# A change to a kernel

A Trainium2 kernel in raw Bass. Each change is traced through the code before it is run; then its result is given, and at the end why.

## The inputs

From the reference program:

~~~python
kernel_name = 'mk_adaln_d1_jaxref_r8_d61b3a'
_drawn_inputs = setup_inputs
def setup_inputs(seed: int=0):
    np.random.seed(seed)
    _w = jnp.asarray
    def _L0_attn_setup():
        import jax, jax.numpy as jnp
        import numpy as np
        INFTY_APPROX = 1e+30
        ROTARY_BASE = 10000.0
        ATTN_SCALE = 1.0 / 128.0
        def rope(x):
            T, D = (x.shape[-2], x.shape[-1])
            half = D // 2
            pos = jnp.arange(T, dtype=jnp.float32)[:, None]
            freqs = jnp.power(ROTARY_BASE, -jnp.arange(half, dtype=jnp.float32) / half)[None, :]
            rad = pos * freqs
            cos = jnp.cos(rad).astype(x.dtype)
            sin = jnp.sin(rad).astype(x.dtype)
            even, odd = jnp.split(x, 2, axis=-1)
            r_even = even * cos - odd * sin
            r_odd = even * sin + odd * cos
            return jnp.concatenate([r_even, r_odd], axis=-1)
        key = jax.random.key(seed)
        ks = jax.random.split(key, 5)
        B, T, M, H, D = (2, 256, 256, 16, 128)
        stddev = M ** (-0.5)
        return {'x': jax.random.normal(ks[0], (B, T, M), dtype=jnp.float32), 'wq': stddev * jax.random.normal(ks[1], (M, H, D), dtype=jnp.float32), 'wk': stddev * jax.random.normal(ks[2], (M, H, D), dtype=jnp.float32), 'wv': stddev * jax.random.normal(ks[3], (M, H, D), dtype=jnp.float32), 'wo': stddev * jax.random.normal(ks[4], (H, D, M), dtype=jnp.float32)}
    _L0_attn_in = _L0_attn_setup()
    def _L0_ffn_setup():
        import jax, jax.numpy as jnp
        import numpy as np
        B, S, H, E, K, I = (2, 128, 256, 32, 8, 96)
        key = jax.random.key(seed)
        ks = jax.random.split(key, 5)
        scaled = lambda k, shp, fan: jax.random.normal(k, shp, jnp.float32) * fan ** (-0.5)
        return {'hidden_states': jax.random.normal(ks[0], (B, S, H), jnp.float32), 'router_w': scaled(ks[1], (E, H), H), 'w_gate': scaled(ks[2], (E, H, I), H), 'w_up': scaled(ks[3], (E, H, I), H), 'w_down': scaled(ks[4], (E, I, H), I)}
    _L0_ffn_in = _L0_ffn_setup()
    _L0_c = _w((lambda *s: np.random.randn(*s).astype(np.float32) * 0.05)(4, 256))
    _L0_wmod = _w((lambda *s: np.random.randn(*s).astype(np.float32) * 0.05)(256, 6 * 256) * 256 ** (-0.5))
    _d = {'L0_attn_x': _L0_attn_in['x'], 'L0_attn_wq': _L0_attn_in['wq'], 'L0_attn_wk': _L0_attn_in['wk'], 'L0_attn_wv': _L0_attn_in['wv'], 'L0_attn_wo': _L0_attn_in['wo'], 'L0_ffn_router_w': _L0_ffn_in['router_w'], 'L0_ffn_w_gate': _L0_ffn_in['w_gate'], 'L0_ffn_w_up': _L0_ffn_in['w_up'], 'L0_ffn_w_down': _L0_ffn_in['w_down'], 'L0_c': _L0_c, 'L0_wmod': _L0_wmod}
    _x0 = _d['L0_attn_x']
    _d['L0_attn_x'] = jax.random.normal(jax.random.fold_in(jax.random.key(seed), 1), (4, 512, 256), dtype=_x0.dtype)
    del _x0
    return _d
def setup_inputs(seed=0):
    import zlib
    import numpy as np
    out = dict(_drawn_inputs(seed))
    spreads = {}
    factors = {'L0_attn_wq': 7.871, 'L0_attn_wk': 7.798}
    for name, (base, spread) in spreads.items():
        noise = np.random.default_rng([zlib.crc32(name.encode()), seed]).standard_normal(out[name].shape)
        drawn = base * np.exp(spread * noise) if base else spread * noise
        out[name] = jnp.asarray(drawn.astype(out[name].dtype))
    for name, factor in factors.items():
        out[name] = (out[name] * factor).astype(out[name].dtype)
    return out
~~~

## The kernel

This version passes the check below. Parts that the changes do not touch are left out, as marked.

~~~python
import numpy as np
import concourse.bass as bass
from concourse import mybir
from contextlib import ExitStack
F32 = mybir.dt.float32
F32R = mybir.dt.float32r
BF16 = mybir.dt.bfloat16
ALU = mybir.AluOpType
ACT = mybir.ActivationFunctionType
AX = mybir.AxisListType
P = 128
B, T, M = 4, 512, 256
H, D = 16, 128
E, I, TOPK = 32, 96, 8
N = B * T
NT = N // P
TB = T // P
C = M // P
HEADS = B * H
PAIRS = H // 2
PER_PAIR = 2 * B
LOOPS = PAIRS - 1
FIRST = 3
CH = E * I // P
STEPS = CH * B
GROUP = 3
PER_GROUP = GROUP * B
GROUPS = CH // GROUP
FIRST_STEP = PER_GROUP + 3
EPS = 1e-5
KS = 3 * E
QB = [3, 2, 1, 0]
SA, CA, GA, SB_, CB, GB = range(6)
Y_CREDIT = 4
ADD_CREDIT = 1
def build(nc, x, xT, cT, wmod, rwT, rope, ident, identb, maskb, selb, wqk, wv, wo, wgu, wd, outT):
    ctx = ExitStack()
    with ctx:
        def sb(name, shape, dt=F32):
            return ctx.enter_context(nc.sbuf_tensor(name, shape, dt))
        def sem(name):
            return ctx.enter_context(nc.semaphore(name))
        accT = sb("accT", [P, C, N])
# ... lines 44 to 61 left out
        h_f = sb("h_f", [P, 4, T])
# ... lines 63 to 66 left out
        def ab(name, shape, dt=F32):
            return att.enter_context(nc.sbuf_tensor(name, shape, dt))
# ... lines 69 to 108 left out
        sil = sb("sil", [P, 2, T])
        silw = sb("silw", [P, 2, T])
        hv = sb("hv", [P, 2, T])
        hv_hi = sb("hv_hi", [P, 2, T], F32R)
        hv_lo = sb("hv_lo", [P, 2, T], F32R)
        PS = ctx.enter_context(nc.psum_tensor("PS", [P, 8, T], F32))
# ... lines 115 to 127 left out
        ld_sel = sem("ld_sel")
# ... lines 129 to 142 left out
        h_ready = sem("h_ready")
        h_hi = sem("h_hi")
        h_lo = sem("h_lo")
# ... lines 146 to 171 left out
        x1_measured = sem("x1_measured")
        x1_copied = sem("x1_copied")
# ... lines 174 to 181 left out
        wlo_e = sem("wlo_e")
        g_done = sem("g_done")
        wb_done = sem("wb_done")
        u_done = sem("u_done")
        down_done = sem("down_done")
        sil_done = sem("sil_done")
        silw_done = sem("silw_done")
        hv_done = sem("hv_done")
        hv_hi_done = sem("hv_hi_done")
        hv_lo_done = sem("hv_lo_done")
        y_added = sem("y_added")
        block = ctx.enter_context(nc.Block())
        def reach(eng, s, v):
            if not isinstance(v, int) or v > 0:
                eng.wait_ge(s, v)
        def place(s):
            return (s % GROUP, s // GROUP) if s < PER_GROUP else ((s // B) % GROUP, s % B)
        def x1_bank(u):
            return (0, 1, 0, 1, 2, 3, 6, 7)[u]
        def h2_bank(i):
            return (0, 1, 4, 5, 5, 5, 5, 5)[i]
        def cols(b):
            return slice(b * T, (b + 1) * T)
# ... lines 205 to 247 left out
        def _(pe):
# ... lines 249 to 252 left out
            def modulation(q0, q1):
# ... lines 254 to 257 left out
                last.then_inc(mod_done, 1)
            def turn_h(i, bank):
                b, c = divmod(i % (B * C), C)
                pe.wait_ge(normed_x, NT * (i // (B * C)) + (b + 1) * TB)
                for t in range(TB):
                    last = nc.tensor.transpose(PS[:, bank, t * P:(t + 1) * P],
                                               xn[:, b * TB + t, c * P:(c + 1) * P], id_f[:, :])
                last.then_inc(ln_turned, 1)
            def turn_x1(u):
                for i in range(2 * u, 2 * u + 2):
                    for c in range(C):
                        o = (i % 2) * M + c * P
                        last = nc.tensor.transpose(PS[:, x1_bank(u), o:o + P], accT[:, c, i * P:(i + 1) * P], id_f[:, :])
                last.then_inc(x1_turned, 1)
# ... lines 272 to 303 left out
            def head(base, s, last_heads=False):
                m = base + s
                par = s % 2
                def score(o):
                    qb = QB[o]
                    w = max(qb + 1, 2) * P
                    if o == 0:
                        pe.wait_ge(rot_lo_done, m * 2 + 2)
                    reach(pe, exped, m * 4 + (o - 1) if not isinstance(m, int) or m * 4 + o - 1 > 0 else 0)
                    q = slice(qb * P, (qb + 1) * P)
                    mm3(Sp[:, o % 2, 0:w], rot_hi[:, par, 0, q], rot_lo[:, par, 0, q],
                        rot_hi[:, par, 1, 0:w], rot_lo[:, par, 1, 0:w], 0, 2)
                    nc.tensor.matmul(Sp[:, o % 2, q], id_b[:, :], mask_b[:, :],
                                     start=False, stop=True).then_inc(scored, 1)
# ... lines 318 to 328 left out
                def qk(k):
                    if not more:
                        return
                    if k == 0 and nxt < 2:
                        pe.wait_ge(wlo_qk, base // 4 + ((s + 1) // 4 + nj + 1) if isinstance(base, int)
                                   else pair * 2 + ((s + 1) // PER_PAIR * 2 + nj + 1))
                    if k == 0 and nj == 0 and isinstance(m, int) and m < PER_PAIR and nb > 0:
                        pe.wait_ge(h_lo, (nb + 1) * C)
                    pe.wait_ge(roped, m * 2 + (k + 1))
                    proj_qk(nj, nb, k)
                pair = base_pair[0]
                if s in (1, 2) and isinstance(m, int):
                    i = (s + 1) * C
                    pe.wait_ge(v_out, s + 2)
                    turn_h(i, 7)
                qk(0)
                score(0)
                if s in (1, 2) and isinstance(m, int):
                    pe.wait_ge(h_ready, i + 1)
                    turn_h(i + 1, 7)
                if last_heads and s == HEADS - 1:
                    pe.wait_ge(added, HEADS - 4 + ADD_CREDIT)
                    pe.wait_ge(roped, 2 * HEADS)
                    turn_x1(0)
                    turn_x1(1)
                score(1)
                qk(1)
                score(2)
                if last_heads and s == HEADS - 1:
                    for u in range(2, 4):
                        pe.wait_ge(x1_measured, u - 1)
                        pe.wait_ge(x1_copied, u - 1)
                        turn_x1(u)
                if not isinstance(m, int) or m >= 1:
                    pe.wait_ge(pt_out, m * 4)
# ... lines 364 to 369 left out
                if not last_heads or s < HEADS - 2:
                    v = (s + 2) % PER_PAIR
                    if v == 0:
                        pe.wait_ge(wlo_v, (s + 2) // PER_PAIR + 1 if isinstance(base, int) else pair + ((s + 2) // PER_PAIR + 1))
                    if not isinstance(m, int) or m >= 3:
                        pe.wait_ge(added, m + (ADD_CREDIT - 2))
                    if isinstance(m, int) and m <= 2:
                        pe.wait_ge(h_lo, 2 * C)
                        pe.wait_ge(h_ready, (m + 2) * C)
                    if isinstance(m, int) and m == 2:
                        pe.wait_ge(h_lo, 3 * C)
                    pe.wait_ge(v_out, m + 2)
                    proj_v(v // 2, v % 2)
# ... lines 383 to 387 left out
                turn(3)
            def y_stage(y, s, pair, last_heads=False):
                if s % PER_PAIR == 0:
                    pe.wait_ge(wlo_o, s // PER_PAIR + 1 if isinstance(y, int) else pair + (s // PER_PAIR + 1))
                pe.wait_ge(ao_lo_done, y + (2 - s % 2))
                pe.wait_ge(added, y + ADD_CREDIT)
                pe.wait_ge(v_out, min(y + 5, HEADS) if isinstance(y, int) else y + 5)
                proj_o((s // 2) % 2, s % 2)
            base_pair = [0]
            pe.sem_inc(projected, Y_CREDIT)
            pe.wait_ge(h_lo, C)
            pe.wait_ge(wlo_qk, 1)
            proj_qk(0, 0, 0)
            proj_qk(0, 0, 1)
            for i in range(C, 2 * C):
                pe.wait_ge(h_ready, i - 1)
                turn_h(i, 4 + i % 2)
            pe.wait_ge(wlo_v, 1)
# ... lines 406 to 409 left out
            proj_v(0, 1)
            pe.wait_ge(h_ready, 2 * C)
            pe.wait_ge(ld_mask, 32)
            for m in range(FIRST):
                head(0, m)
            pe.wait_ge(h_lo, B * C)
            with pe.Fori(0, LOOPS) as p:
                base_pair[0] = p
# ... lines 418 to 432 left out
            def logits(half):
                pe.wait_ge(h2_ready, 2 * C * (half + 1))
                pe.wait_ge(ld_router, 16)
                for i in range(NT // 2):
                    tok = slice((half * NT // 2 + i) * P, (half * NT // 2 + i + 1) * P)
                    for c in range(C):
                        last = nc.tensor.matmul(PS[:, 5, i * E:(i + 1) * E], h2_f[:, c, tok], rw_sb[:, c, :],
                                                start=(c == 0), stop=(c == C - 1))
                last.then_inc(logits_done, 1)
            def turn_w(half):
                pe.wait_ge(w_split, half + 1)
                wps = PS[:, 5, :].bitcast(BF16)
                for i in range(NT // 2):
                    last = nc.tensor.transpose(wps[0:KS, i * P:(i + 1) * P],
                                               w_b[:, half * NT // 2 + i].rearrange("p s e -> p (s e)"), id_b[:, :])
                last.then_inc(wT_done, 1)
# ... lines 449 to 453 left out
            logits(0)
            def gate_up(j, b, k, t):
                bank = (0 if k == 0 else 2) + t % 2
                for c in range(C):
                    last = mm3(PS[:, bank], gu_hi[:, j, c, k], gu_lo[:, j, c, k],
                               hT_hi[:, c, cols(b)], hT_lo[:, c, cols(b)], c, C)
                return last
# ... lines 461 to 465 left out
            def select(base, s, grp):
                t = base + s
                j, b = place(s)
                if isinstance(base, int):
                    chunk = j if s < PER_GROUP else s // B
                    sel = sel_b[:, chunk * P:(chunk + 1) * P]
                else:
                    sel = sel_b[:, bass.ds(grp * (GROUP * P) + (s // B) * P, P)]
                bank = 4 + s % 2 if s >= PER_GROUP else 4
                if s < PER_GROUP:
                    pe.wait_ge(wT_ready, b // 2 + 1)
                reach(pe, silw_done, t if s <= PER_GROUP else t - 1)
                nc.tensor.matmul(PS[:, bank], sel, wT_b[:, cols(b)], start=True, stop=True).then_inc(wb_done, 1)
            def step(base, s, grp):
                t = base + s
                j, b = place(s)
                if s >= PER_GROUP and b == 0:
                    pe.wait_ge(wlo_e, grp + (s // B + 1) if isinstance(base, int) else grp * GROUP + (s // B + 1))
                reach(pe, sil_done, t - 1)
                gate_up(j, b, 0, s).then_inc(g_done, 1)
                if s >= PER_GROUP:
                    select(base, s, grp)
                else:
                    after_gate(s)
                reach(pe, hv_done, t - 1)
                gate_up(j, b, 1, s).then_inc(u_done, 1)
                if s >= PER_GROUP:
                    down_stage(t - 1, s - 1)
            def down_stage(t, s):
                pe.wait_ge(hv_lo_done, t + 1)
                reach(pe, y_added, t)
                down(place(s)[0], s % 2)
            def turn_h2_late(i):
                reach(pe, h2_ready, i if i > 2 * C else 0)
                turn_h(B * C + i, h2_bank(i))
            def after_gate(t):
                if t == 2:
                    pe.wait_ge(wT_ready, 1)
                    turn_h2_late(4)
                if t == 3:
                    turn_h2_late(7)
                if t == 6:
                    turn_w(1)
            def after_up(t):
                if t == 2:
                    turn_h2_late(5)
            def after_down(t):
                if t == 2:
                    turn_h2_late(6)
                if t == 3:
                    logits(1)
            pe.wait_ge(h_lo, B * C + C)
            for t in range(2):
                pe.wait_ge(wlo_e, t + 1)
                pe.wait_ge(x1_copied, t + 5)
                step(0, t, 0)
            turn_w(0)
            pe.wait_ge(ld_sel, 16)
            select(0, 0, 0)
            select(0, 1, 0)
            pe.wait_ge(x1_copied, NT // 2)
            down_stage(0, 0)
            for t in range(2, PER_GROUP):
                if t == 2:
                    pe.wait_ge(wlo_e, GROUP)
                if t % GROUP == 0:
                    pe.wait_ge(h_lo, B * C + C * (t // GROUP + 1))
                step(0, t, 0)
                after_up(t)
                select(0, t, 0)
                down_stage(t - 1, t - 1)
                after_down(t)
            for t in range(PER_GROUP, FIRST_STEP):
                step(0, t, 0)
            with pe.Fori(0, GROUPS - 2) as g:
                for s in range(FIRST_STEP, FIRST_STEP + PER_GROUP):
                    step(g * PER_GROUP, s, g)
            for t in range(FIRST_STEP + (GROUPS - 2) * PER_GROUP, STEPS):
                step(0, t, 0)
            down_stage(STEPS - 1, STEPS - 1)
        @block.scalar
        def _(act):
# ... lines 548 to 561 left out
            def h_high(b):
                for c in range(C):
                    i = b * C + c
                    act.wait_ge(h_ready, i + 1)
                    nc.scalar.activation(hT_hi[:, c, cols(b)], h_f[:, i % 4], ACT.Copy).then_inc(h_hi, 1)
            def deviation(n, t0, t1):
                act.wait_ge(var_ready, n)
                nc.scalar.activation(std[:, t0:t1], std[:, t0:t1], ACT.Sqrt).then_inc(std_ready, 1)
# ... lines 570 to 576 left out
            def split_e(j, n, used):
                act.wait_ge(ld_e[j], n)
                reach(act, down_done, used)
                nc.scalar.activation(gu_hi[:, j], raw_gu[:, j], ACT.Copy)
                nc.scalar.activation(d_hi[:, j], raw_d[:, j], ACT.Copy).then_inc(whi_e, 1)
            def v_copy(v, s):
                act.wait_ge(v_done, v + 1)
                if not isinstance(v, int) or v >= 4:
                    act.wait_ge(pv_done, v - (2 + s % 2))
                nc.scalar.activation(vals[:, (s // 2) % 2, 2 * (s % 2):2 * (s % 2) + 2, :],
                                     VYp.rearrange("p (t d) -> p t d", t=2), ACT.Copy).then_inc(v_out, 1)
            def head(base, s, pair, last_heads=False):
                m = base + s
                par = s % 2
                def exp(o):
                    qb = QB[o]
                    w = (qb + 1) * P
                    act.wait_ge(maxed, m * 4 + (o + 1))
                    reach(act, turned, m * 4 + (o - 3) if not isinstance(m, int) or m > 0 else 0)
                    nc.scalar.activation(prob[:, qb, 0:w], Sp[:, o % 2, 0:w], ACT.Exp, bias=negmax[:, par, o:o + 1],
                                         accum_out=rowsum[:, par, o:o + 1]).then_inc(exped, 1)
# ... lines 598 to 626 left out
                if not isinstance(m, int) or m >= 1:
                    out_high(m - 1, s - 1)
                pt_copy(0)
                if last_heads and s == HEADS - 1:
                    copy_x1(2)
                    copy_x1(3)
                if not last_heads or s < HEADS - 2:
                    v_copy(m + 2, s + 2)
                exp(3)
                pt_copy(1)
                if more:
                    rot_high(m + 1, s + 1, 1)
                pt_copy(2)
                pt_copy(3)
                if last_heads and s == HEADS - 2:
                    act.wait_ge(qk_done, 2 * HEADS)
                    act.wait_ge(v_done, HEADS)
                    act.wait_ge(wlo_o, PAIRS)
                    split_e(0, 32, 0)
# ... lines 646 to 648 left out
            def copy_x1(u):
                act.wait_ge(x1_measured, u + 1)
                nc.scalar.activation(xn[:, 2 * u:2 * u + 2, :],
                                     PS[:, x1_bank(u)].rearrange("p (t m) -> p t m", t=2),
                                     ACT.Copy).then_inc(x1_copied, 1)
            def rot_high(h, s, k):
                act.wait_ge(rotated, h * 2 + (k + 1))
                reach(act, scored, h * 4 - 4 if not isinstance(h, int) or h > 1 else 0)
                nc.scalar.activation(rot_hi[:, s % 2, k], rot_f[:, k], ACT.Copy).then_inc(rot_hi_done, 1)
            def out_high(h, s):
                act.wait_ge(pv_done, h + 1)
                act.wait_ge(projected, h + (Y_CREDIT - 2 - s % 2))
                nc.scalar.activation(ao_hi[:, (s // 2) % 2, s % 2, :], Op, ACT.Copy).then_inc(ao_hi_done, 1)
# ... lines 662 to 664 left out
            v_copy(1, 1)
            h_high(1)
            for m in range(FIRST):
                head(0, m, 0)
            with act.Fori(0, LOOPS) as p:
                for s in range(FIRST, FIRST + PER_PAIR):
                    head(p * PER_PAIR, s, p)
            for s in range(FIRST + LOOPS * PER_PAIR, HEADS):
                head(0, s, 0, last_heads=True)
            deviation(3, 0, NT // 2)
            out_high(HEADS - 1, HEADS - 1)
            def modulate(i):
                b, c = divmod(i, C)
                act.wait_ge(ln_turned, B * C + i + 1)
                nc.scalar.activation(h2_f[:, c, cols(b)], PS[:, h2_bank(i)], ACT.Identity,
                                     bias=mod[:, SB_ * C + c, b:b + 1],
                                     scale=mod[:, CB * C + c, b:b + 1]).then_inc(h2_ready, 1)
            def high2(i):
                b, c = divmod(i, C)
                act.wait_ge(h2_ready, i + 1)
                nc.scalar.activation(hT_hi[:, c, cols(b)], h2_f[:, c, cols(b)], ACT.Copy).then_inc(h_hi, 1)
            def router_exp(half):
                act.wait_ge(shifted, half + 1)
                t = slice(half * NT // 2, (half + 1) * NT // 2)
                nc.scalar.activation(ex[:, t, :], logit[:, t, :], ACT.Exp).then_inc(ex_done, 1)
            def silu(t, s):
                act.wait_ge(g_done, t + 1)
                reach(act, silw_done, t - 1)
                nc.scalar.activation(sil[:, s % 2], PS[:, s % 2], ACT.Silu).then_inc(sil_done, 1)
            def high(t, s):
                act.wait_ge(hv_done, t + 1)
                reach(act, down_done, t - 1)
                nc.scalar.activation(hv_hi[:, s % 2], hv[:, s % 2], ACT.Copy).then_inc(hv_hi_done, 1)
            def step(base, s, grp, end=False):
                t = base + s
                silu(t, s)
                high(t, s)
                q = s // B + 2
                if s >= PER_GROUP and s % B == 1 and not (end and q >= CH):
                    split_e(q % GROUP, grp * 32 + 32 * (q // GROUP + 1), base + (s - 1))
# ... lines 705 to 710 left out
            for i in range(C, 2 * C):
                modulate(i)
            for i in range(C, 2 * C):
                high2(i)
            router_exp(0)
            copy_x1(6)
            copy_x1(7)
            deviation(4, NT // 2, NT)
            for t in range(PER_GROUP):
                if t == 4:
                    router_exp(1)
                silu(t, t)
                if t == 2:
                    modulate(4)
                    modulate(5)
                if t == 3:
                    modulate(7)
                high(t, t)
                if t == 2:
                    modulate(6)
                if t in (3, 4):
                    high2(2 * t - 2)
                    high2(2 * t - 1)
                if t in (10, 11):
                    split_e(t - 10, 64, t)
            for t in range(PER_GROUP, FIRST_STEP):
                step(0, t, 0)
            with act.Fori(0, GROUPS - 2) as g:
                for s in range(FIRST_STEP, FIRST_STEP + PER_GROUP):
                    step(g * PER_GROUP, s, g)
            for t in range(FIRST_STEP + (GROUPS - 2) * PER_GROUP, STEPS):
                step(0, t, 0, end=True)
        @block.vector
        def _(dve):
# ... lines 745 to 749 left out
            def measure(t, src):
                return nc.vector.bn_stats(stats[:, t, :], src)
            def variances(t0, t1):
                for t in range(t0, t1):
                    last = nc.vector.bn_aggr(meanvar[:, t, :], stats[:, t, :])
                settle(last)
                nc.vector.tensor_scalar(std[:, t0:t1], meanvar[:, t0:t1, 1], EPS, None, ALU.add).then_inc(var_ready, 1)
            def inverses(n, t0, t1):
                dve.wait_ge(std_ready, n)
                settle(nc.vector.reciprocal(rstd[:, t0:t1], std[:, t0:t1]))
            def norm(t0, t1):
                for t in range(t0, t1):
                    nc.vector.tensor_scalar(xn[:, t, :], xn[:, t, :], meanvar[:, t, 0:1], rstd[:, t:t + 1],
                                            ALU.subtract, ALU.mult).then_inc(normed_x, 1)
            def modulate(i):
                b, c = divmod(i, C)
                dve.wait_ge(ln_turned, i + 1)
                reach(dve, h_lo, i - 3)
                bank = 4 + i % 2 if i < 2 * C else 7
                nc.vector.tensor_scalar(h_f[:, i % 4], PS[:, bank], mod[:, CA * C + c, b:b + 1],
                                        mod[:, SA * C + c, b:b + 1], ALU.mult, ALU.add).then_inc(h_ready, 1)
            def batch_stats(b):
                dve.wait_ge(ld_x[b], 16)
# ... lines 773 to 793 left out
            def rope_cos(h, s, k):
                dve.wait_ge(qk_done, h * 2 + (k + 1))
                reach(dve, rotated, h * 2 + (k - 1) if not isinstance(h, int) or h > 0 else 0)
                nc.vector.tensor_tensor(cosx[:, k], QKp[:, k], rope_sb[:, k], ALU.mult)
            def rope_sin(h, s, k):
                nc.vector.tensor_tensor(sinx[0:64, k], QKp[64:128, k], rope_sb[64:128, 2 + k], ALU.mult)
                nc.vector.tensor_tensor(sinx[64:128, k], QKp[0:64, k], rope_sb[0:64, 2 + k],
                                        ALU.mult).then_inc(roped, 1)
            def out_low(h, s):
                dve.wait_ge(ao_hi_done, h + 1)
                u, j = (s // 2) % 2, s % 2
                nc.vector.tensor_tensor(ao_lo[:, u, j, :], Op, ao_hi[:, u, j, :].bitcast(F32),
                                        ALU.subtract).then_inc(ao_lo_done, 1)
            def add_y(y, s):
                b, c = (s // 2) % B, s % 2
                dve.wait_ge(projected, y + (1 + Y_CREDIT))
                nc.vector.scalar_tensor_tensor(accT[:, c, cols(b)], VYp, gate[:, 0, c, b:b + 1], accT[:, c, cols(b)],
                                               ALU.mult, ALU.add).then_inc(added, 1)
            def measure_x1(u):
                dve.wait_ge(x1_turned, u + 1)
                for t in range(2 * u, 2 * u + 2):
                    last = measure(t, PS[:, x1_bank(u), (t % 2) * M:(t % 2 + 1) * M])
                last.then_inc(x1_measured, 1)
            def head(base, s, last_heads=False):
                m = base + s
                par = s % 2
                def row_max(o):
                    w = (QB[o] + 1) * P
                    dve.wait_ge(scored, m * 4 + (o + 1))
                    nc.vector.tensor_reduce(negmax[:, par, o:o + 1], Sp[:, o % 2, 0:w], AX.X, ALU.max,
                                            negate=True).then_inc(maxed, 1)
                def scale(o):
                    qb = QB[o]
                    w = (qb + 1) * P
                    dve.wait_ge(exped, m * 4 + (o + 1))
                    nc.vector.reciprocal(rinv[:, par, o:o + 1], rowsum[:, par, o:o + 1]).then_inc(inverted, 1)
                    dve.wait_ge(inverted, m * 4 + (o + 1))
                    nc.vector.tensor_scalar(prob[:, qb, 0:w], prob[:, qb, 0:w], rinv[:, par, o:o + 1], None,
                                            ALU.mult).then_inc(scaled, 1)
                more = not last_heads or s < HEADS - 1
                if not isinstance(m, int) or m >= 3:
                    add_y(m - 3, s - 3)
                first_norm = isinstance(m, int) and m in (1, 2)
                if first_norm:
                    modulate((m + 1) * C)
                if more:
                    rope_cos(m + 1, s + 1, 0)
                row_max(0)
                if first_norm:
                    modulate((m + 1) * C + 1)
                if last_heads and s == HEADS - 1:
                    for u in range(2):
                        measure_x1(u)
                if more:
                    rope_sin(m + 1, s + 1, 0)
                row_max(1)
                scale(0)
                row_max(2)
                if last_heads and s == HEADS - 1:
                    for u in range(2, 4):
                        measure_x1(u)
                if more:
                    rope_cos(m + 1, s + 1, 1)
                    rope_sin(m + 1, s + 1, 1)
                scale(1)
                scale(2)
                if not isinstance(m, int) or m >= 1:
                    out_low(m - 1, s - 1)
                row_max(3)
                scale(3)
            dve.sem_inc(added, ADD_CREDIT)
            dve.wait_ge(ld_rope, 16)
            for k in range(2):
                rope_cos(0, 0, k)
                rope_sin(0, 0, k)
            for i in range(C, 2 * C):
# ... lines 870 to 886 left out
            settle(nc.vector.tensor_scalar(gabs[:, :], gabs[:, :], 0.25, None, ALU.max))
            nc.vector.tensor_tensor(gate[:, :], gabs[:, :], gsign[:, :], ALU.mult).then_inc(mod_ready, 1)
            for m in range(1, FIRST):
                head(0, m)
            dve.wait_ge(mod_ready, 2)
            dve.wait_ge(ld_acc, 16)
            with dve.Fori(0, LOOPS) as p:
                for s in range(FIRST, FIRST + PER_PAIR):
                    head(p * PER_PAIR, s)
            for s in range(FIRST + LOOPS * PER_PAIR, HEADS):
                head(0, s, last_heads=True)
            dve.wait_ge(x1_measured, NT // 4)
            variances(0, NT // 2)
            add_y(HEADS - 3, HEADS - 3)
            out_low(HEADS - 1, HEADS - 1)
            inverses(3, 0, NT // 2)
            dve.wait_ge(x1_copied, NT // 4)
            norm(0, NT // 2)
            add_y(HEADS - 2, HEADS - 2)
            measure_x1(4)
            measure_x1(5)
            add_y(HEADS - 1, HEADS - 1)
            def router_shift(half):
                dve.wait_ge(logits_done, half + 1)
                t = slice(half * NT // 2, (half + 1) * NT // 2)
                lg = PS[:, 5, 0:NT // 2 * E].rearrange("p (i e) -> p i e", e=E)
                settle(nc.vector.tensor_reduce(lmax[:, t], lg, AX.X, ALU.max))
                nc.vector.tensor_tensor(logit[:, t, :], lg, lmax[:, t].unsqueeze(2).to_broadcast([P, NT // 2, E]),
                                        ALU.subtract).then_inc(shifted, 1)
            def router_top(half):
                dve.wait_ge(ex_done, half + 1)
                t = slice(half * NT // 2, (half + 1) * NT // 2)
                for i in range(half * NT // 2, (half + 1) * NT // 2):
                    last = nc.vector.max(top[:, i, :], ex[:, i, :])
                settle(last)
                for i in range(half * NT // 2, (half + 1) * NT // 2):
                    last = nc.vector.match_replace(out=rest[:, i, :], in_to_replace=top[:, i, :],
                                                   in_values=ex[:, i, :], imm_value=0.0)
                settle(last)
                settle(nc.vector.tensor_tensor(w_f[:, t, :], ex[:, t, :], rest[:, t, :], ALU.subtract))
                settle(nc.vector.tensor_reduce(wsum[:, t], w_f[:, t, :], AX.X, ALU.add))
                settle(nc.vector.reciprocal(winv[:, t], wsum[:, t]))
            def router_weights(half):
                t = slice(half * NT // 2, (half + 1) * NT // 2)
                settle(nc.vector.tensor_tensor(w_f[:, t, :], w_f[:, t, :],
                                               winv[:, t].unsqueeze(2).to_broadcast([P, NT // 2, E]), ALU.mult))
                settle(nc.vector.tensor_copy(w_b[:, t, 0, :], w_f[:, t, :]))
                settle(nc.vector.tensor_tensor(w_r[:, t, :], w_f[:, t, :], w_b[:, t, 0, :], ALU.subtract))
                settle(nc.vector.tensor_copy(w_b[:, t, 1, :], w_r[:, t, :]))
                nc.vector.tensor_tensor(w_b[:, t, 2, :], w_r[:, t, :], w_b[:, t, 1, :],
                                        ALU.subtract).then_inc(w_split, 1)
            def router_out(half):
                dve.wait_ge(wT_done, half + 1)
                nc.vector.tensor_copy(wT_b[:, half * N // 2:(half + 1) * N // 2],
                                      PS[0:KS, 5, :].bitcast(BF16)).then_inc(wT_ready, 1)
            def weigh(t, s):
                dve.wait_ge(sil_done, t + 1)
                dve.wait_ge(wb_done, t + 1)
                nc.vector.tensor_tensor(silw[:, s % 2], PS[:, 4 + s % 2 if s >= PER_GROUP else 4], sil[:, s % 2], ALU.mult).then_inc(silw_done, 1)
            def times_up(t, s):
                dve.wait_ge(u_done, t + 1)
                dve.wait_ge(silw_done, t + 1)
                reach(dve, hv_lo_done, t - 1)
                nc.vector.tensor_tensor(hv[:, s % 2], PS[:, 2 + s % 2], silw[:, s % 2], ALU.mult).then_inc(hv_done, 1)
            def add_down(t, s):
                b = place(s)[1]
                dve.wait_ge(down_done, t + 1)
                for c in range(C):
                    last = nc.vector.scalar_tensor_tensor(accT[:, c, cols(b)], PS[:, 6 + c], gate[:, 1, c, b:b + 1],
                                                          accT[:, c, cols(b)], ALU.mult, ALU.add)
                last.then_inc(y_added, 1)
            def step(base, s):
                t = base + s
                weigh(t, s)
                times_up(t, s)
                if isinstance(t, int) and t == 5:
                    router_weights(1)
                if not isinstance(t, int) or t >= 1:
                    add_down(t - 1, s - 1)
            router_shift(0)
            measure_x1(6)
            measure_x1(7)
            dve.wait_ge(x1_measured, NT // 2)
            variances(NT // 2, NT)
            router_top(0)
            router_weights(0)
            inverses(4, NT // 2, NT)
            dve.wait_ge(x1_copied, NT // 2)
            norm(NT // 2, NT - TB)
            router_out(0)
            for t in range(FIRST_STEP):
                if t == 6:
                    router_out(1)
                step(0, t)
                if t == 0:
                    norm(NT - TB, NT)
                if t == 3:
                    router_shift(1)
                if t == 4:
                    router_top(1)
            with dve.Fori(0, GROUPS - 2) as g:
                for s in range(FIRST_STEP, FIRST_STEP + PER_GROUP):
                    step(g * PER_GROUP, s)
            for t in range(FIRST_STEP + (GROUPS - 2) * PER_GROUP, STEPS):
                step(0, t)
            add_down(STEPS - 1, STEPS - 1)
        @block.gpsimd
        def _(pool):
            def low(dst, src, hi):
                return nc.gpsimd.tensor_tensor(dst, src, hi.bitcast(F32), ALU.subtract)
            def low_qk(j, n):
                pool.wait_ge(whi_qk, n)
                low(qk_lo[:, j], raw_qk[:, j], qk_hi[:, j]).then_inc(wlo_qk, 1)
            def low_v(n):
                pool.wait_ge(whi_v, n)
                low(v_lo[:, :, :], raw_v[:, :, :], v_hi[:, :, :]).then_inc(wlo_v, 1)
            def low_o(n):
                pool.wait_ge(whi_o, n)
                low(o_lo[:, :, :], raw_o[:, :, :], o_hi[:, :, :]).then_inc(wlo_o, 1)
            def h_low(b, r=0):
                for c in range(C):
                    i = b * C + c
                    pool.wait_ge(h_hi, B * C * r + i + 1)
                    src = h_f[:, i % 4] if r == 0 else h2_f[:, c, cols(b)]
                    low(hT_lo[:, c, cols(b)], src, hT_hi[:, c, cols(b)]).then_inc(h_lo, 1)
            low_qk(0, 1)
            h_low(0)
            low_v(1)
            def rotate(h, s, k):
                pool.wait_ge(roped, h * 2 + (k + 1))
                nc.gpsimd.tensor_tensor(rot_f[:, k], cosx[:, k], sinx[:, k], ALU.add).then_inc(rotated, 1)
                pool.wait_ge(rot_hi_done, h * 2 + (k + 1))
                low(rot_lo[:, s % 2, k], rot_f[:, k], rot_hi[:, s % 2, k]).then_inc(rot_lo_done, 1)
            def head(base, s, pair, last_heads=False):
                m = base + s
                nl = s // PER_PAIR
                r = s % PER_PAIR
                if not last_heads:
                    if r == 6:
                        low_v(pair + (nl + 2))
                        low_qk(0, pair * 2 + (2 * nl + 3))
                    if r == 7:
                        low_qk(1, pair * 2 + (2 * nl + 4))
                if r == 2:
                    low_o(pair + (nl + 1))
                if isinstance(m, int) and m in (1, 2):
                    h_low(m + 1)
                if not last_heads or s < HEADS - 1:
                    rotate(m + 1, s + 1, 0)
                    rotate(m + 1, s + 1, 1)
# ... lines 1037 to 1042 left out
            with pool.Fori(0, LOOPS) as p:
                for s in range(FIRST, FIRST + PER_PAIR):
                    head(p * PER_PAIR, s, p)
            for s in range(FIRST + LOOPS * PER_PAIR, HEADS):
                head(0, s, 0, last_heads=True)
            def low_e(j, n):
                pool.wait_ge(whi_e, n)
                low(gu_lo[:, j], raw_gu[:, j], gu_hi[:, j])
                low(d_lo[:, j], raw_d[:, j], d_hi[:, j]).then_inc(wlo_e, 1)
            def step(base, s, grp, end=False):
                t = base + s
                pool.wait_ge(hv_hi_done, t + 1)
                low(hv_lo[:, s % 2], hv[:, s % 2], hv_hi[:, s % 2]).then_inc(hv_lo_done, 1)
                q = s // B + 2
                if s >= PER_GROUP and s % B == 1 and not (end and q >= CH):
                    low_e(q % GROUP, grp * GROUP + (q + 1))
            for q in range(GROUP):
                low_e(q, q + 1)
            h_low(0, 1)
            h_low(1, 1)
            for t in range(PER_GROUP):
                step(0, t, 0)
                if t in (3, 4):
                    h_low(t - 1, 1)
                if t in (10, 11):
                    low_e(t - 10, t - 6)
            for t in range(PER_GROUP, FIRST_STEP):
                step(0, t, 0)
            with pool.Fori(0, GROUPS - 2) as g:
                for s in range(FIRST_STEP, FIRST_STEP + PER_GROUP):
                    step(g * PER_GROUP, s, g)
            for t in range(FIRST_STEP + (GROUPS - 2) * PER_GROUP, STEPS):
                step(0, t, 0, end=True)
def kernel(L0_attn_x, L0_attn_wq, L0_attn_wk, L0_attn_wv, L0_attn_wo, L0_ffn_router_w,
# ... lines 1077 to 1095 left out
    arrays = {
# ... lines 1097 to 1105 left out
        "selb": np.tile(np.repeat(np.eye(E), I, axis=1), (3, 1)).astype(bf),
# ... lines 1107 to 1114 left out
    aps = [nc.dram_tensor(k, v.shape, mybir.dt.from_np(v.dtype), kind="ExternalInput").ap() for k, v in arrays.items()]
    outT = nc.dram_tensor("outT", (P, C, N), F32, kind="ExternalOutput").ap()
# ... lines 1117 to 1121 left out
~~~

## The check

Each version is built for the chip and then run in the instruction-level simulator with its race detector on. The run must end, and the outputs must be finite and agree with the reference within bounds. A version can fail by a data race, a semaphore race, a deadlock, NaN or inf, wrong values, a read of memory that it has not written, or a refusal by the build. The simulator fills memory that was never written with NaN and refuses most reads of bytes that still belong to an earlier tile. The race detector takes semaphore waits and drains, with what follows from them, as order. Queue order serves between TensorE's matmuls and transposes, except in the row-tile case below; on another engine it does not order a compute instruction's write after an earlier compute instruction's read, whatever the distance. It also counts as data races, when nothing orders them, two engines on one PSUM bank and 32-partition quadrant, reads included; two matmuls from different row tiles of one tiling mode into one bank and quadrant; and two Pool instructions in which different Q7 cores both read or both write the same 16 partitions, the cores being counted from each operand's start partition. A wait on an engine's compute instruction covers its earlier compute instructions. Most reads of SBUF or PSUM bytes last written under another tensor's name are refused, padding included.

## Change 1, to the kernel above

~~~diff
--- before.py
+++ after.py
@@ -31,6 +31,7 @@
 KS = 3 * E
 QB = [3, 2, 1, 0]
 SA, CA, GA, SB_, CB, GB = range(6)
+WEIGHED = {3: [0], 4: [1], 5: [2], 6: [3], 7: [4], 8: [5], 9: [6, 7, 8], 10: [9, 10], 11: [11]}
 Y_CREDIT = 4
 ADD_CREDIT = 1
 def build(nc, x, xT, cT, wmod, rwT, rope, ident, identb, maskb, selb, wqk, wv, wo, wgu, wd, outT):
@@ -342,15 +343,15 @@
                     pe.wait_ge(v_out, s + 2)
                     turn_h(i, 7)
                 qk(0)
-                score(0)
-                if s in (1, 2) and isinstance(m, int):
-                    pe.wait_ge(h_ready, i + 1)
-                    turn_h(i + 1, 7)
                 if last_heads and s == HEADS - 1:
                     pe.wait_ge(added, HEADS - 4 + ADD_CREDIT)
                     pe.wait_ge(roped, 2 * HEADS)
                     turn_x1(0)
                     turn_x1(1)
+                score(0)
+                if s in (1, 2) and isinstance(m, int):
+                    pe.wait_ge(h_ready, i + 1)
+                    turn_h(i + 1, 7)
                 score(1)
                 qk(1)
                 score(2)
@@ -474,23 +475,22 @@
                 bank = 4 + s % 2 if s >= PER_GROUP else 4
                 if s < PER_GROUP:
                     pe.wait_ge(wT_ready, b // 2 + 1)
-                reach(pe, silw_done, t if s <= PER_GROUP else t - 1)
+                if s <= PER_GROUP:
+                    reach(pe, hv_done, t)
+                else:
+                    pe.wait_ge(silw_done, t - 1)
                 nc.tensor.matmul(PS[:, bank], sel, wT_b[:, cols(b)], start=True, stop=True).then_inc(wb_done, 1)
             def step(base, s, grp):
                 t = base + s
                 j, b = place(s)
-                if s >= PER_GROUP and b == 0:
+                if b == 0:
                     pe.wait_ge(wlo_e, grp + (s // B + 1) if isinstance(base, int) else grp * GROUP + (s // B + 1))
                 reach(pe, sil_done, t - 1)
                 gate_up(j, b, 0, s).then_inc(g_done, 1)
-                if s >= PER_GROUP:
-                    select(base, s, grp)
-                else:
-                    after_gate(s)
-                reach(pe, hv_done, t - 1)
+                select(base, s, grp)
+                pe.wait_ge(hv_done, t - 1)
                 gate_up(j, b, 1, s).then_inc(u_done, 1)
-                if s >= PER_GROUP:
-                    down_stage(t - 1, s - 1)
+                down_stage(t - 1, s - 1)
             def down_stage(t, s):
                 pe.wait_ge(hv_lo_done, t + 1)
                 reach(pe, y_added, t)
@@ -498,43 +498,41 @@
             def turn_h2_late(i):
                 reach(pe, h2_ready, i if i > 2 * C else 0)
                 turn_h(B * C + i, h2_bank(i))
-            def after_gate(t):
-                if t == 2:
+            for t in range(PER_GROUP):
+                j, b = place(t)
+                if t < GROUP:
+                    pe.wait_ge(wlo_e, t + 1)
+                if j == 0:
+                    pe.wait_ge(h_lo, B * C + C * (b + 1))
+                reach(pe, sil_done, t - 1)
+                gate_up(j, b, 0, t).then_inc(g_done, 1)
+                if t == 3:
+                    turn_w(0)
+                if t == 9:
+                    turn_w(1)
+                if t < 2:
+                    pe.wait_ge(x1_copied, t + 5)
+                reach(pe, silw_done, t - 1)
+                gate_up(j, b, 1, t).then_inc(u_done, 1)
+                if t == 4:
                     pe.wait_ge(wT_ready, 1)
                     turn_h2_late(4)
-                if t == 3:
+                if t == 5:
+                    turn_h2_late(6)
+                for u in WEIGHED.get(t, []):
+                    if u == 0:
+                        pe.wait_ge(ld_sel, 16)
+                    select(0, u, 0)
+                    if u == 1:
+                        pe.wait_ge(x1_copied, NT // 2)
+                    if u > 0:
+                        down_stage(u - 1, u - 1)
+                if t == 4:
+                    turn_h2_late(5)
+                if t == 5:
                     turn_h2_late(7)
                 if t == 6:
-                    turn_w(1)
-            def after_up(t):
-                if t == 2:
-                    turn_h2_late(5)
-            def after_down(t):
-                if t == 2:
-                    turn_h2_late(6)
-                if t == 3:
                     logits(1)
-            pe.wait_ge(h_lo, B * C + C)
-            for t in range(2):
-                pe.wait_ge(wlo_e, t + 1)
-                pe.wait_ge(x1_copied, t + 5)
-                step(0, t, 0)
-            turn_w(0)
-            pe.wait_ge(ld_sel, 16)
-            select(0, 0, 0)
-            select(0, 1, 0)
-            pe.wait_ge(x1_copied, NT // 2)
-            down_stage(0, 0)
-            for t in range(2, PER_GROUP):
-                if t == 2:
-                    pe.wait_ge(wlo_e, GROUP)
-                if t % GROUP == 0:
-                    pe.wait_ge(h_lo, B * C + C * (t // GROUP + 1))
-                step(0, t, 0)
-                after_up(t)
-                select(0, t, 0)
-                down_stage(t - 1, t - 1)
-                after_down(t)
             for t in range(PER_GROUP, FIRST_STEP):
                 step(0, t, 0)
             with pe.Fori(0, GROUPS - 2) as g:
@@ -671,7 +669,6 @@
                     head(p * PER_PAIR, s, p)
             for s in range(FIRST + LOOPS * PER_PAIR, HEADS):
                 head(0, s, 0, last_heads=True)
-            deviation(3, 0, NT // 2)
             out_high(HEADS - 1, HEADS - 1)
             def modulate(i):
                 b, c = divmod(i, C)
@@ -717,20 +714,18 @@
             copy_x1(7)
             deviation(4, NT // 2, NT)
             for t in range(PER_GROUP):
-                if t == 4:
+                if t in (5, 6):
+                    high2(2 * t - 6)
+                    high2(2 * t - 5)
+                if t == 7:
                     router_exp(1)
                 silu(t, t)
-                if t == 2:
-                    modulate(4)
-                    modulate(5)
-                if t == 3:
-                    modulate(7)
-                high(t, t)
-                if t == 2:
-                    modulate(6)
-                if t in (3, 4):
-                    high2(2 * t - 2)
-                    high2(2 * t - 1)
+                if t in (4, 5):
+                    modulate(2 * t - 4)
+                for u in WEIGHED.get(t, []):
+                    high(u, u)
+                if t in (4, 5):
+                    modulate(2 * t - 3)
                 if t in (10, 11):
                     split_e(t - 10, 64, t)
             for t in range(PER_GROUP, FIRST_STEP):
@@ -838,12 +833,12 @@
                     modulate((m + 1) * C)
                 if more:
                     rope_cos(m + 1, s + 1, 0)
+                if last_heads and s == HEADS - 1:
+                    for u in range(2):
+                        measure_x1(u)
                 row_max(0)
                 if first_norm:
                     modulate((m + 1) * C + 1)
-                if last_heads and s == HEADS - 1:
-                    for u in range(2):
-                        measure_x1(u)
                 if more:
                     rope_sin(m + 1, s + 1, 0)
                 row_max(1)
@@ -857,6 +852,9 @@
                     rope_sin(m + 1, s + 1, 1)
                 scale(1)
                 scale(2)
+                if last_heads and s == HEADS - 1:
+                    dve.wait_ge(x1_measured, NT // 4)
+                    variances(0, NT // 2)
                 if not isinstance(m, int) or m >= 1:
                     out_low(m - 1, s - 1)
                 row_max(3)
@@ -895,13 +893,11 @@
                     head(p * PER_PAIR, s)
             for s in range(FIRST + LOOPS * PER_PAIR, HEADS):
                 head(0, s, last_heads=True)
-            dve.wait_ge(x1_measured, NT // 4)
-            variances(0, NT // 2)
             add_y(HEADS - 3, HEADS - 3)
-            out_low(HEADS - 1, HEADS - 1)
             inverses(3, 0, NT // 2)
             dve.wait_ge(x1_copied, NT // 4)
             norm(0, NT // 2)
+            out_low(HEADS - 1, HEADS - 1)
             add_y(HEADS - 2, HEADS - 2)
             measure_x1(4)
             measure_x1(5)
@@ -939,15 +935,24 @@
                 dve.wait_ge(wT_done, half + 1)
                 nc.vector.tensor_copy(wT_b[:, half * N // 2:(half + 1) * N // 2],
                                       PS[0:KS, 5, :].bitcast(BF16)).then_inc(wT_ready, 1)
-            def weigh(t, s):
+            def times_weight(t, s):
                 dve.wait_ge(sil_done, t + 1)
                 dve.wait_ge(wb_done, t + 1)
-                nc.vector.tensor_tensor(silw[:, s % 2], PS[:, 4 + s % 2 if s >= PER_GROUP else 4], sil[:, s % 2], ALU.mult).then_inc(silw_done, 1)
+                nc.vector.tensor_tensor(silw[:, s % 2], PS[:, 4 + s % 2], sil[:, s % 2], ALU.mult).then_inc(silw_done, 1)
             def times_up(t, s):
                 dve.wait_ge(u_done, t + 1)
                 dve.wait_ge(silw_done, t + 1)
+                dve.wait_ge(hv_lo_done, t - 1)
+                nc.vector.tensor_tensor(hv[:, s % 2], PS[:, 2 + s % 2], silw[:, s % 2], ALU.mult).then_inc(hv_done, 1)
+            def up_first(t):
+                dve.wait_ge(sil_done, t + 1)
+                dve.wait_ge(u_done, t + 1)
+                nc.vector.tensor_tensor(h_f[:, t % 4], PS[:, 2 + t % 2], sil[:, t % 2], ALU.mult).then_inc(silw_done, 1)
+            def weight_after(t):
+                dve.wait_ge(silw_done, t + 1)
+                dve.wait_ge(wb_done, t + 1)
                 reach(dve, hv_lo_done, t - 1)
-                nc.vector.tensor_tensor(hv[:, s % 2], PS[:, 2 + s % 2], silw[:, s % 2], ALU.mult).then_inc(hv_done, 1)
+                nc.vector.tensor_tensor(hv[:, t % 2], PS[:, 4], h_f[:, t % 4], ALU.mult).then_inc(hv_done, 1)
             def add_down(t, s):
                 b = place(s)[1]
                 dve.wait_ge(down_done, t + 1)
@@ -957,33 +962,41 @@
                 last.then_inc(y_added, 1)
             def step(base, s):
                 t = base + s
-                weigh(t, s)
+                times_weight(t, s)
                 times_up(t, s)
-                if isinstance(t, int) and t == 5:
-                    router_weights(1)
-                if not isinstance(t, int) or t >= 1:
-                    add_down(t - 1, s - 1)
+                add_down(t - 1, s - 1)
             router_shift(0)
             measure_x1(6)
             measure_x1(7)
             dve.wait_ge(x1_measured, NT // 2)
             variances(NT // 2, NT)
             router_top(0)
+            up_first(0)
             router_weights(0)
-            inverses(4, NT // 2, NT)
-            dve.wait_ge(x1_copied, NT // 2)
-            norm(NT // 2, NT - TB)
+            up_first(1)
             router_out(0)
-            for t in range(FIRST_STEP):
+            for t in range(2, PER_GROUP):
+                if t == 9:
+                    router_out(1)
+                up_first(t)
+                if t == 7:
+                    router_top(1)
+                for u in WEIGHED.get(t, []):
+                    weight_after(u)
+                    if u > 0:
+                        add_down(u - 1, u - 1)
+                if t == 3:
+                    inverses(4, NT // 2, NT)
+                    dve.wait_ge(x1_copied, NT // 2)
+                    norm(NT // 2, NT - TB)
+                if t == 4:
+                    norm(NT - TB, NT)
                 if t == 6:
-                    router_out(1)
+                    router_shift(1)
+                if t == 8:
+                    router_weights(1)
+            for t in range(PER_GROUP, FIRST_STEP):
                 step(0, t)
-                if t == 0:
-                    norm(NT - TB, NT)
-                if t == 3:
-                    router_shift(1)
-                if t == 4:
-                    router_top(1)
             with dve.Fori(0, GROUPS - 2) as g:
                 for s in range(FIRST_STEP, FIRST_STEP + PER_GROUP):
                     step(g * PER_GROUP, s)
@@ -1049,21 +1062,24 @@
                 pool.wait_ge(whi_e, n)
                 low(gu_lo[:, j], raw_gu[:, j], gu_hi[:, j])
                 low(d_lo[:, j], raw_d[:, j], d_hi[:, j]).then_inc(wlo_e, 1)
+            def hv_low(t, s):
+                pool.wait_ge(hv_hi_done, t + 1)
+                low(hv_lo[:, s % 2], hv[:, s % 2], hv_hi[:, s % 2]).then_inc(hv_lo_done, 1)
             def step(base, s, grp, end=False):
                 t = base + s
-                pool.wait_ge(hv_hi_done, t + 1)
-                low(hv_lo[:, s % 2], hv[:, s % 2], hv_hi[:, s % 2]).then_inc(hv_lo_done, 1)
+                hv_low(t, s)
                 q = s // B + 2
-                if s >= PER_GROUP and s % B == 1 and not (end and q >= CH):
+                if s % B == 1 and not (end and q >= CH):
                     low_e(q % GROUP, grp * GROUP + (q + 1))
             for q in range(GROUP):
                 low_e(q, q + 1)
             h_low(0, 1)
             h_low(1, 1)
             for t in range(PER_GROUP):
-                step(0, t, 0)
-                if t in (3, 4):
-                    h_low(t - 1, 1)
+                if t in (5, 6):
+                    h_low(t - 3, 1)
+                for u in WEIGHED.get(t, []):
+                    hv_low(u, u)
                 if t in (10, 11):
                     low_e(t - 10, t - 6)
             for t in range(PER_GROUP, FIRST_STEP):
~~~

### Trace

1. The hunks, in order.
 - Constant `WEIGHED` is added: a map from FFN step to the steps weighed there. It covers 0 to 11 once each.
 - PE `head`: at s = 63, `turn_x1(0)` and `turn_x1(1)` (banks 0, 1) move ahead of `score(0)`.
 - PE `select` and `step`: waits change to `hv_done` for s <= 12. `step` now always selects and runs `down_stage`.
 - PE first group: a new loop with `gate_up`, `turn_w`, `turn_h2_late`, `select`, `down_stage` and `logits(1)` (banks 0 to 5, and `down`).
 - ACT: `deviation(3, 0, NT // 2)` is removed. It wrote `std` and incremented `std_ready`.
 - ACT first group: new order for `modulate`, `high2`, `high` and `router_exp(1)`.
 - DVE `head`: `measure_x1(0)` and `(1)` move before `row_max(0)`. `variances(0, NT // 2)` moves into head 63.
 - DVE tail: `out_low(63)` goes after `norm(0, NT // 2)`.
 - DVE FFN: `times_weight`, `up_first` and `weight_after` appear. Products go through `h_f[:, t % 4]`, and the router calls are re-placed.
 - Pool: `hv_low` is split from `step`, and the first group follows `WEIGHED`.

2. PE head 63. The moved lines wait for `added` >= 64 - 4 + 1 = 61 and `roped` >= 128. Does either need `score(0)` of head 63? `added` starts at 1 by `dve.sem_inc(added, ADD_CREDIT)`, so 61 needs 60 adds, that is `add_y(0)` to `add_y(59)`. DVE reaches `add_y(59)` in its head 62. `roped` = 128 comes from `rope_sin(63, 63, 1)`, also in DVE head 62, after its `row_max(2)`, which PE's head 62 feeds. Neither rests on a score of head 63. The q/k projections of head 63 were issued by PE within head 62. The tokens turned are blocks 0 to 3, batch 0. The last `add_y` for batch 0 has s = 57, because (s // 2) % 4 = 0 for 56 and 57, so its add is covered by 61.

3. DVE head 63. It now runs `add_y(60)`, then `measure_x1(0)` and `(1)`, which wait for `x1_turned` >= 1 and 2, then `row_max(0)`. `add_y(60)` waits for `projected` >= 65; with the credit of 4 that is the 61st projection. The y-stage call sites are partly left out. No printed line puts a projection between the old and the new place of the turns, which differ only by `score(0)`. `score(0)` waits for `rot_lo_done` 128, coming from Pool and ACT after `roped`, so it does not wait on `measure_x1`. The pair therefore moves without a cycle: turns, measures, score, maximum. `measure_x1` reads banks 0 and 1 only after the turn's increment; for its u = 2, 3 the PE still waits for `x1_measured` and `x1_copied` of u - 1.

4. `variances(0, NT // 2)` in head 63. `dve.wait_ge(x1_measured, NT // 4)` asks for 4, met by the four measures earlier in the same head. `bn_aggr` therefore reads completed `stats`, `settle` (body left out) stands before `std` is formed, and the add increments `var_ready` to its third value. That count is consistent with the passing code, whose third use was `deviation(3, ...)` waiting for `var_ready` >= 3.

5. The removed ACT call. Its definition is:
 `act.wait_ge(var_ready, n)` and `nc.scalar.activation(std[:, t0:t1], std[:, t0:t1], ACT.Sqrt).then_inc(std_ready, 1)`.
 Is it re-added anywhere? No added line of the diff contains `deviation`. Could an unprinted ACT line hold it? Line numbers settle that the diff changes nothing there: the PE hunk `-498,43 +498,41` leaves an offset of -2, and the next hunk is `-671,7 +669,6`, so old lines 541 to 670, which contain all of ACT's `head`, are unchanged. Left-out lines there belong to the passing version, in which the printed third call came after all heads.

6. Could an unprinted earlier line already bring `std_ready` to 3? In the passing version the DVE's `inverses(3, 0, NT // 2)` waits for `std_ready` >= 3 and reads the `std` that ACT's `deviation(3, ...)` wrote. If 3 had been reached before that Sqrt, `std_ready` would have been 4 before `deviation(4, ...)`, `inverses(4, ...)` would have read unordered, and a cross-engine race would have failed the version. A second Sqrt of the same `std` in a left-out head line would also have waited for `var_ready` 3, which DVE in the passing version gave only after its last head. Placed near head 63's end it could exist in form, but it would make `std_ready` 4 before `deviation(4, ...)`, and `inverses(4, ...)` would then read unordered. So at most two increments precede this point.

7. The waiting chain after the change. DVE, after `add_y(61)`, stops at `dve.wait_ge(std_ready, 3)`. The only remaining printed increment is `deviation(4, NT // 2, NT)` on ACT. Can ACT get there? ACT first passes `out_high(63, 63)`, which depends on `pv_done` and `projected`, then comes to `for i in range(C, 2 * C): modulate(i)`. For i = 2 this waits for `ln_turned` >= 8 + 2 + 1 = 11. `ln_turned` is raised by PE's `turn_h`; the first-layer-norm turns give 8, and the second-norm ones wait for `normed_x` >= 16 * 1 + (0 + 1) * 4 = 20 and above.

8. `normed_x` stands at 16 from the first norm. The next increments are from `norm(0, NT // 2)`, which follows `inverses(3, ...)` on the DVE queue. DVE waits for ACT's third `std_ready`; ACT waits for `ln_turned`; PE waits for `normed_x`; DVE would have supplied it. The cycle is closed. Moreover `deviation(4, ...)` itself waits for `var_ready` >= 4, from `variances(NT // 2, NT)`, which is also behind `inverses(3, ...)` on DVE. That second cycle needs only the two printed calls.

9. `out_low(63)` after `norm`. PE's y-stage for 62 waits for `ao_lo_done` >= 62 + 2 = 64, that is this call, and `add_y(62)` follows it, so this move alone makes no cycle. With DVE stuck before it, it only adds PE to the stalled engines.

10. The FFN places, briefly. `WEIGHED` at t = 9 is [6, 7, 8]. PE `select(7)` waits for `hv_done` >= 7, given by DVE's `weight_after(6)`, which needs `wb_done` 7 from `select(6)`; in turn `high(6)` and `hv_low(6)` serve `down_stage(6)`. DVE's `add_down(6)` follows `weight_after(7)`, which needs `select(7)`, and that precedes `down_stage(6)` on PE. This order runs. `up_first(t)` writes `h_f[:, t % 4]`; at t = 9 slot 1 last held t = 5, read by `weight_after(5)` in trip 8, whose `hv_done` 6 preceded `select(6)`. These accesses lie after the stall and are never reached.

11. Is any fault met before the stall? The moved head-63 work of steps 2 to 4 has its waits, and banks 0 and 1 are handed from PE to DVE by `x1_turned`. The new `bn_aggr` reads follow the explicit wait on `x1_measured`. No race is found up to the second norm. The missing increment does not depend on the schedule: every run stops with DVE at `std_ready` >= 3. The forecast is a deadlock, met right after the attention heads, because the square root of the second norm's first half was taken off ACT and nothing supplies it.

Verdict before the run: it deadlocks (chance of passing: 3 in 100).

### Result

The version deadlocked.

~~~text
DeadlockException: Deadlock detected!
simulate(): machine quiescent with 46 timeline(s) still parked — deadlock:
  core 0 I-1789: parked on SemWait { wait: SyncWait { sync_type: semaphore, id: 126, ant_name: Some("normed_x"), wait_mode: sem_ge_imm, wait_value: Some(20), wait_reg: None }, receive_overhead_ns: 29 }
  core 0 I-3729: parked on SemWait { wait: SyncWait { sync_type: semaphore, id: 127, ant_name: Some("ln_turned"), wait_mode: sem_ge_imm, wait_value: Some(9), wait_reg: None }, receive_overhead_ns: 8 }
[cut]
~~~

## Trying a fix

Steps 5 to 8 found it: the third `std_ready` increment left with `deviation(3, 0, NT // 2)`. The message shows the same circle, with `normed_x` 20 and `ln_turned` 9, likely an unprinted `modulate(0)`; it is then cut. ACT must supply the root after its heads, before `out_high(63)`.

~~~diff
--- before.py
+++ after.py
@@ -670,4 +670,5 @@
             for s in range(FIRST + LOOPS * PER_PAIR, HEADS):
                 head(0, s, 0, last_heads=True)
+            deviation(3, 0, NT // 2)
             out_high(HEADS - 1, HEADS - 1)
             def modulate(i):
~~~

DVE gives `var_ready` 3 inside head 63 before it needs `std_ready` 3, so the call closes the circle and opens none. The stall hid the first expert group. There each `h_f` slot is reused after ACT has passed `high(t - 4)`, and bank 5 passes through `wT_ready`, `h2_ready` and `w_split`. The later `out_low(63)` is the remaining risk, since the bank of `Op` is left out. A pass is likely. Chance of passing: 90 in 100.

The patched version passed the check.

The pass confirms that one restored call cures the stall; nothing was run on a chip. The removal of the square root from its old place is taken back; the rest of change 1 stays. "Must supply the root after its heads, before `out_high(63)`" is too strong at both ends. DVE issues `variances(0, NT // 2)` before `row_max(3)`, so ACT's head 63, after `exp(3)`, would also do. So would the place just after `out_high(63)`: in the first kernel DVE's `out_low(63)` waited for that call ahead of `inverses(3, 0, NT // 2)`, so it does not need the root. The place just after `out_high(63)` was not run. The `modulate(0)` is a guess at left-out lines. The `h_f` and bank orders were not tested alone.

## Why change 1 failed

A wait needs an increment that can be reached without passing that wait. The rule comes from the code; the Trainium skill's page "Debugging Trainium Hangs" lists unsatisfiable semaphore waits as a cause of kernel hangs, so a chip would hang too (not run). Before the change, ACT's call stood between DVE's `variances(0, NT // 2)` and `inverses(3, 0, NT // 2)`, needing only the first of them.

The trace in hindsight. The forecast was right. Steps 5 to 8 decided it.

Step 7 counts 11 rightly for i = 2, but it is false in having ACT come from `out_high(63, 63)` straight to `for i in range(C, 2 * C): modulate(i)`: the message has a `ln_turned` wait for 9, the value for i = 0. That call likely sits in left-out lines.

Step 9's "it only adds PE to the stalled engines" is false: PE's turn waits for `normed_x` 20, which DVE's stall withholds wherever `out_low(63)` stands.

Step 10's "whose `hv_done` 6 preceded `select(6)`" does not order `up_first(9)`: `select(6)` is issued after the `u_done` it awaits. Its wait for `sil_done` 10 orders it, since ACT passes `high(5)`, and with it `hv_done` 6, before `silu(9)`.

Step 6 inferred about left-out lines; the patched version, with one call added, supports it. Its pass also bears out the moved turns and the new order of the first expert group.

To carry over. When a rescheduling diff moves one engine's half of a handshake and deletes the other engine's call, search the added lines for that call, then count whether the semaphore can still reach the value of each wait that remains, leaving out the increments that lie behind that wait. Here `deviation(4, NT // 2, NT)` would make the third increment, but it lies behind the wait for 3.
